# A change to a kernel

A Trainium2 kernel in raw Bass. Each change is traced through the code before it is run; then its result is given, and at the end why.

## The inputs

From the reference program:

~~~python
kernel_name = 'mk_macaron_d1_jaxref_r8_033e99'
~~~

The reference program's inputs, by name, type and shape:

~~~text
L0_attn_x: float32 [4, 1024, 128]
L0_attn_norm1_w: float32 [128]
L0_attn_in_proj_w: float32 [548, 128]
L0_attn_conv_w: float32 [288, 4]
L0_attn_conv_b: float32 [288]
L0_attn_A_log: float32 [4, 16]
L0_attn_dt_bias: float32 [4]
L0_attn_D: float32 [4]
L0_attn_out_proj_w: float32 [128, 256]
L0_attn_norm2_w: float32 [128]
L0_attn_gate_w: float32 [352, 128]
L0_attn_up_w: float32 [352, 128]
L0_attn_down_w: float32 [128, 352]
L0_ffn_sw1: float32 [128, 256]
L0_ffn_sw2: float32 [128, 256]
L0_ffn_sw3: float32 [256, 128]
L0_ffn_ew1: float32 [8, 128, 256]
L0_ffn_ew2: float32 [8, 128, 256]
L0_ffn_ew3: float32 [8, 256, 128]
L0_ffn_rw: float32 [128, 8]
L0_ffn_rb: float32 [8]
~~~

## The kernel

This version passes the check below. Parts that the changes do not touch are left out, as marked.

~~~python
import numpy as np
import concourse.bass as bass
from concourse import mybir
from contextlib import ExitStack
F32 = mybir.dt.float32
F32R = mybir.dt.float32r
U32 = mybir.dt.uint32
I16 = mybir.dt.int16
BF16 = mybir.dt.bfloat16
ALU = mybir.AluOpType
ACT = mybir.ActivationFunctionType
P = 128
TOK = 4096
BT = 512
NB = TOK // BT
TT = BT // P
HID = 256
NE = 8
NT = 2 * TOK // P + NE
NPAIR = NT // 2
STRIDE = TOK + P
DUMMY = NE * STRIDE
ROW = P + 2
XIN = 8
YRING = 4
# ... lines 26 to 31 stand in the diff
SQ = SEQ // BT
DI = 256
NH = 4
DH = DI // NH
DS = 16
TAPS = 4
CH = 32
CT = P // CH
CB = BT // CH
FF = 352
FC = 3
RMS_EPS = 1e-6
IN_COLS = 2 * DI + 2 * DS + NH
ROUND = 1.5 * 2 ** 23
TWO_PI = 6.283185
LARGEST = 5e34
C_NORM1, C_NORM2, C_CONVB, C_CONVBC, C_ALOG, C_DTB, C_D, C_OFFC, C_OFFB, C_TAPBC = 0, 1, 2, 4, 5, 6, 7, 9, 10, 11
NCOL = 15
ARENA = 9219
class Steps:
    def __init__(self, eng, sem, per, turn):
        self.eng, self.sem, self.per, self.turn, self.k = eng, sem, per, turn, 0
    def step(self, instruction):
        self.k += 1
        instruction.then_inc(self.sem, 1)
    def settle(self):
        self.eng.wait_ge(self.sem, self.turn * self.per + self.k)
    def close(self):
        assert self.k == self.per, (self.k, self.per)
class Own:
# ... lines 62 to 68 left out
def macaron(nc, A, out):
    ctx = ExitStack()
    with ctx:
# ... lines 72 to 93 left out
        w_raw = part(0, [P, NE, 2 * HID])
# ... lines 95 to 100 left out
        w_shared = sb("w_shared", [P, 2 * HID])
        w_shared_down = sb("w_shared_down", [P, 2, P])
        up_hi = sb("up_hi", [P, NE, 2 * HID], F32R)
        up_lo = sb("up_lo", [P, NE, 2 * HID], F32R)
# ... lines 105 to 120 left out
        y_in = (rows.rearrange("p t c -> p (t c)")[:, 0:4 * TT * 2 * P].rearrange("p (r t c) -> p r t c", r=4, t=TT),
                arena[:, 0:NB * TT * 2 * P].rearrange("p (r t c) -> p r t c", r=NB, t=TT))
        xt = sb("xt", [P, 2, BT])
        xt_at = (xt[:, 0, :], xt[:, 1, :], xt_more[:, 0, :], xt_more[:, 1, :])
# ... lines 125 to 135 left out
        share = sb("share", [P, 2, TOK // P])
# ... lines 137 to 150 left out
        ps_a = ps("ps_a", [P, 2, BT])
        ps_b = ps("ps_b", [P, 2, BT])
        ps_go = ps("ps_go", [P, 2, BT])
        ps_tr = ps("ps_tr", [P, 2, BT])
        ps_pair = (ps_a, ps_b)
        ps_d, ps_k = ps_go[:, 0, :], ps_go[:, 1, :]
        ps_t, ps_r = ps_tr[:, 0, :], ps_tr[:, 1, :]
        ps_turn = (ps_k, ps_t, ps_r)
# ... lines 159 to 231 left out
        banks = [pair[:, k, :] for pair in (ps_a, ps_b, ps_go, ps_tr) for k in range(2)]
# ... lines 233 to 242 left out
        block_in = [sem(f"block_in{i}") for i in range(NB)]
# ... lines 244 to 264 left out
        xt_ready = sem("xt_ready")
# ... lines 266 to 276 left out
        b_ps_ready = sem("b_ps_ready")
# ... lines 278 to 280 left out
        shared_added = sem("shared_added")
# ... lines 282 to 290 left out
        hid_e_done = sem("hid_e_done")
        ht_ps_ready = sem("ht_ps_ready")
        ht_ready = sem("ht_ready")
        y_ps_ready = sem("y_ps_ready")
        answer_ready = sem("answer_ready")
        combined = sem("combined")
        second_scaled = sem("second_scaled")
        own_dve = sem("own_dve")
        own_pool = sem("own_pool")
        wm_in = sem("wm_in")
        conv_in = sem("conv_in")
        col_in = sem("col_in")
        mixer_const = sem("mixer_const")
        mixer_const_act = sem("mixer_const_act")
        mixer_const_dve = sem("mixer_const_dve")
        features_clear = sem("features_clear")
        (amv_ready, arstd_ready, zn_ready, zt_ps_ready, zt_ready, bc_ps_ready, dt_ps_ready, silu_bc_done,
         bct_ps_ready, bc_n2_ready, bc_norm_ready, bcn_ready, rep_ps_ready, softplus_parts, dt_ready, theta_ready,
         inv_ready, decay_args_ready, decays_ready, angle_in_ready, turns_ready, phase_c_ready, phase_b_ready,
         sine_c_done, sine_b_done, cf_ready, cfs_ready, bf_ready, cfx_ready, tm_ps_ready, tm_ready, gram_ps_ready,
         gram_ready, ds_ps_ready, state_ready, o_ps_ready, y_ready, mix_ps_ready, hmv_ready, hr_ready, hn_ready,
         hnt_ps_ready, hnt_ready, gate_ps_ready, up_ps_ready, silu_g_done, hf_ready, ffn_ps_ready, mixer_done,
         dt_read, oy_ready, chunk_logs_ready, hb_ready, state_clear, own_act, own_dve_front, own_pool_pre,
         own_pool_refs) = (sem("m_" + n) for n in (
            "amv", "arstd", "zn", "zt_ps", "zt", "bc_ps", "dt_ps", "silu_bc", "bct_ps", "bc_n2", "bc_norm", "bcn",
            "rep_ps", "softplus", "dt", "theta", "inv", "decay_args", "decays", "angle_in", "turns", "phase_c",
            "phase_b", "sine_c", "sine_b", "cf", "cfs", "bf", "cfx", "tm_ps", "tm", "gram_ps", "gram", "ds_ps",
            "state", "o_ps", "y", "mix_ps", "hmv", "hr", "hn", "hnt_ps", "hnt", "gate_ps", "up_ps", "silu_g", "hf",
            "ffn_ps", "mixer_done", "dt_read", "oy", "chunk_logs", "hb", "state_clear", "own_act", "own_dve_front",
            "own_pool_pre", "own_pool_refs"))
# ... lines 321 to 326 stand in the diff
        def do(work, block, *which):
            if block:
                work(*block, *which)
        def early(block):
            return block if block and SQ * block[0] + block[1] < EARLY else None
        def not_last(block):
            return block if block and SQ * block[0] + block[1] < NB - 1 else None
        def in_order(body):
            for n in range(-8, NB + 9):
                body(lambda k: (((n + k) // SQ, (n + k) % SQ) if 0 <= n + k < NB else None))
        ROUTE_CONST = 9
        MIXER_CONST = 18
        def table(engine, tensor, at, n, top_value):
            return nc.values_load_multi_w_load_instructions(
                tensor[0:1, at:at + n], engines=[engine], min_val=0, max_val=top_value,
                skip_runtime_bounds_check_because="computed on the chip from counts that the shapes bound")[1]
        block = ctx.enter_context(nc.Block())
        @block.sync
        def _(sp):
            xv = A["L0_attn_x"].rearrange("b (t p) d -> p (b t) d", p=P)
            for n in range(NB):
                sp.dma_start(x[:, n * TT:(n + 1) * TT, :], xv[:, n * TT:(n + 1) * TT, :]).then_inc(block_in[n], 16)
                if n == 0:
                    sp.dma_start(rw[:, :], A["L0_ffn_rw"]).then_inc(small_in, 16)
                    sp.dma_start(rb[:, :], A["L0_ffn_rb"].rearrange("(a e) -> a e", a=1).broadcast_to([P, NE])).then_inc(small_in, 16)
                if n == 3:
                    sp.dma_start(w_shared[:, 0:HID], A["L0_ffn_sw1"]).then_inc(shared_in, 16)
                    sp.dma_start(w_shared[:, HID:2 * HID], A["L0_ffn_sw2"]).then_inc(shared_in, 16)
                    sp.dma_start(w_shared_down[:, :, :], A["L0_ffn_sw3"].rearrange("(k p) d -> p k d", p=P)).then_inc(shared_in, 16)
            for n in range(2):
                es = slice(4 * n, 4 * n + 4)
                sp.dma_start(w_raw[:, es, 0:HID], A["L0_ffn_ew1"][es].rearrange("e d h -> d e h")).then_inc(experts_in[n], 16)
                sp.dma_start(w_raw[:, es, HID:], A["L0_ffn_ew2"][es].rearrange("e d h -> d e h")).then_inc(experts_in[n], 16)
            for e in range(NE):
                sp.dma_start(w_down_e[:, e, :, :],
                             A["L0_ffn_ew3"][e].rearrange("(k p) d -> p k d", p=P)).then_inc(experts_down_in, 16)
            sp.dma_start(taps_in.rearrange("p k c -> p (k c)"),
                         A["conv_taps"].broadcast_to([P, TAPS * (DI + 2 * DS)])).then_inc(conv_in, 16)
            sp.dma_start(columns_in, A["in_proj_t"]).then_inc(conv_in, 16)
            sp.dma_start(col[:, :], A["columns"]).then_inc(col_in, 16)
            sp.dma_start(w_z[:, :], A["in_proj_t"][:, 0:DI]).then_inc(wm_in, 16)
            sp.dma_start(w_out[:, :, :], A["out_proj_t"].rearrange("(k p) d -> p k d", p=P)).then_inc(wm_in, 16)
            sp.dma_start(w_gate[:, :], A["gate_t"]).then_inc(wm_in, 16)
            sp.dma_start(w_up[:, :], A["up_t"]).then_inc(wm_in, 16)
            sp.dma_start(w_down[:, 0:2, :], A["down_t"][0:2 * P].rearrange("(k p) d -> p k d", p=P)).then_inc(wm_in, 16)
            sp.dma_start(w_down[0:FF - 2 * P, 2, :], A["down_t"][2 * P:FF]).then_inc(wm_in, 16)
            sp.wait_ge(route_const, ROUTE_CONST)
            sp.dma_start(xs[DUMMY:DUMMY + P, :], fill[:, :]).then_inc(fill_stored, 16)
            sp.wait_ge(fill_stored, 16)
            yv = ys.rearrange("(n p t k) d -> n p t (k d)", n=NB, p=P, k=2)
            ov = out.rearrange("b (t p) d -> p (b t) d", p=P)
            for call in range(2):
                sp.wait_ge(pads_ready, call + 1)
                pads = table(mybir.EngineType.SP, pad_row, 0, NE, DUMMY - P)
                for e in range(NE):
                    sp.dma_start(xs[bass.ds(pads[e], P), :], fill[:, :]).then_inc(pads_stored, 16)
                sp.wait_ge(tiles_ready, call + 1)
# ... lines 384 to 390 stand in the diff
                    if i >= XIN:
                        sp.wait_ge(t_ps_ready, call * NPAIR + (i - XIN) // 2 + 1)
                        sp.wait_ge(dest_ready, call * NPAIR + (i - XIN) // 2 + 1)
                    sp.dma_start(x_tiles[:, i % XIN, :], xs[bass.ds(at[i], P), :]).then_inc(tile_in[i % XIN], 16)
                for r in range(YRING):
                    sp.wait_ge(y_stored[r], 32 * (NPAIR // YRING) * (call + 1))
                ring = BACK[call]
                for n in range(NB):
                    if n >= ring:
                        sp.wait_ge(combined, call * NB + n - ring + 1)
                    sp.dma_start(y_in[call][:, n % ring, :, :], yv[n]).then_inc(block_in[n], 16)
            for n in range(NB):
                sp.wait_ge(combined, NB + n + 1)
                sp.dma_start(ov[:, n * TT:(n + 1) * TT, :], x[:, n * TT:(n + 1) * TT, :]).then_inc(out_stored, 16)
            sp.wait_ge(out_stored, 16 * NB)
        def pool_mixer_const(pool):
            m = mixer_const
            pool.memset(restart[:, :, :], 1.0).then_inc(m, 1)
            pool.memset(restart_small[:, :, :], 1.0).then_inc(m, 1)
            pool.memset(causal[:, :, :, :], 1.0).then_inc(m, 1)
            pool.memset(own_head[:, :], 1.0).then_inc(m, 1)
            pool.memset(halo_zero[:, :], 0.0).then_inc(m, 1)
            pool.memset(gram[:, :, :, :, :], 0.0).then_inc(m, 1)
            pool.memset(half8[:, :], 0.5).then_inc(m, 1)
            pool.memset(phase[:, 0, 0:1], 0.0).then_inc(m, 1)
            pool.memset(pow_in[:, 0:1], float(np.e)).then_inc(m, 1)
            pool.wait_ge(col_in, 16)
            pool.tensor_scalar(pow_in[:, 1:2], col[:, C_ALOG:C_ALOG + 1], 0.5, None, ALU.mult).then_inc(m, 1)
            pool.tensor_scalar(pow_in[:, 2:3], col[:, C_ALOG:C_ALOG + 1], -0.5, None, ALU.mult).then_inc(m, 1)
            pool.wait_ge(m, 11)
# ... lines 421 to 585 left out
        def pool_rstd(pool, own, turn, blocks=1):
# ... lines 587 to 591 left out
        def pool_scatter(pool, turn, which=range(2 * TT)):
# ... lines 593 to 603 left out
        def pool_answers(pool, call, p):
            pair = call * NPAIR + p
            pool.wait_ge(dest_ready, pair + 1)
            pool.wait_ge(answer_ready, pair + 1)
# ... lines 608 to 612 left out
        def pool_ffn(pool, own, call):
# ... lines 614 to 628 left out
            for p in range(NPAIR):
# ... lines 630 to 641 left out
        def act_mixer_const(act):
            act.wait_ge(conv_in, 32)
            act.activation(w_dt.rearrange("p (h c) -> p h c", h=NH),
                           columns_in[:, IN_COLS - NH:].rearrange("p (h a) -> p h a", a=1).broadcast_to([P, NH, 2 * DS]),
                           ACT.Copy).then_inc(mixer_const_act, 1)
            act.activation(w_bc[:, :], columns_in[:, 2 * DI:2 * DI + 2 * DS], ACT.Copy).then_inc(mixer_const_act, 1)
        def act_mixer(act):
# ... lines 649 to 654 left out
            def z_norm(b, q):
# ... lines 656 to 658 left out
                for t in range(TT):
                    r = act.activation(zn[:, t, :], x_tile(b, q, t), ACT.Identity, bias=offset[:, n % 4, 0, t:t + 1],
                                       scale=azr[:, n % 4, t:t + 1])
                r.then_inc(zn_ready, 1)
            def h_start(b, q):
# ... lines 664 to 667 left out
                for t in range(TT):
                    r = act.activation(hb[:, t, :], x_tile(b, q, t), ACT.Identity, bias=offset[:, n % 4, 1, t:t + 1],
                                       scale=arstd[:, n % 4, t:t + 1])
                r.then_inc(hb_ready, 1)
            def zt_copy(b, q):
# ... lines 673 to 681 left out
                halo_own.step(act.activation(zt[:, 0:TAPS - 1], halo, ACT.Copy))
                halo_own.settle()
                halo_own.step(act.activation(zt[:, TAPS - 1:], pb["zt"], ACT.Copy, scale=col[:, C_NORM1:C_NORM1 + 1]))
# ... lines 685 to 695 left out
            def bc_copy(b, q):
# ... lines 697 to 699 left out
                act.activation(bc_raw[:, :], pb["bc"][:, 0:TAPS - 1 + P], ACT.Copy).then_inc(bc_raw_ready, 1)
# ... lines 701 to 711 left out
            def softplus_exp(b, q):
                own.settle()
                own.step(act.activation(t0[q], t0[q], ACT.Exp, scale=-1.0))
# ... lines 715 to 717 left out
            def theta(b, q):
                n = SQ * b + q
                act.wait_ge(dt_ready, n + 1)
                step(act.activation(t0[q], t1[q], ACT.Square, scale=root_a[:, :]))
                act.activation(t2[q], t1[q], ACT.Copy, scale=root_a[:, :])
                act.activation(t3[q], t0[q], ACT.Ln, bias=1.0).then_inc(theta_ready, 1)
            def root(b, q):
# ... lines 725 to 727 left out
                own.step(act.activation(t4[q], t3[q], ACT.Exp, scale=0.5))
# ... lines 729 to 731 left out
            def inverse_exp(b, q):
                own.settle()
                act.activation(t4[q], t4[q], ACT.Exp, scale=-1.0).then_inc(inv_ready, 1)
            def decays(b, q):
                n = SQ * b + q
                act.wait_ge(decay_args_ready, n + 1)
                act.activation(decay[:, q, :, :], decay[:, q, :, :], ACT.Exp, scale=-0.5).then_inc(decays_ready, 1)
# ... lines 739 to 741 left out
                act.activation(cfs[:, q, :], t5, ACT.Exp, scale=-0.5).then_inc(decays_ready, 1)
                act.activation(t0[q], t0[q], ACT.Exp, scale=0.5).then_inc(decays_ready, 1)
            def arctan(b, q):
# ... lines 745 to 747 left out
                act.activation(t2[q], t2[q], ACT.Copy, scale=float(1 / np.pi)).then_inc(turns_ready, 1)
            def sine_c(b, q):
                n = SQ * b + q
                act.wait_ge(phase_c_ready, n + 1)
                act.activation(t6[q], t6[q], ACT.Sin, scale=TWO_PI).then_inc(sine_c_done, 1)
            def sine_b(b, q):
                n = SQ * b + q
                act.wait_ge(phase_b_ready, n + 1)
                act.activation(t3[q], t3[q], ACT.Sin, scale=TWO_PI).then_inc(sine_b_done, 1)
            def tm_copy(b, q, k):
# ... lines 758 to 761 left out
                act.activation(tm[:, k % 2, :], pb["tm"][k][:, 0:DI + P], ACT.Copy).then_inc(tm_ready, 1)
            def hnt_copy(b, q):
# ... lines 764 to 766 left out
                act.activation(hnt, pb["hnt"], ACT.Copy, scale=col[:, C_NORM2:C_NORM2 + 1]).then_inc(hnt_ready, 1)
# ... lines 768 to 773 left out
            def c_places(b, q):
# ... lines 775 to 778 left out
                for h in range(NH):
                    rows_of = slice(h * CH, (h + 1) * CH)
                    act.activation(cfx[rows_of].rearrange("p t (j h c) -> p t j h c", j=CT, h=NH)[:, :, :, h, :],
                                   t6[q][rows_of].rearrange("p (t j c) -> p t j c", t=TT, j=CT), ACT.Copy).then_inc(cfx_ready, 1)
# ... lines 783 to 793 left out
                do(silu_gate, at(-8), 0)
                do(silu_gate, at(-8), 1)
                do(c_places, at(-6))
                do(silu_gate, at(-8), 2)
                do(silu_u, at(-5), 1)
                do(silu_u, at(-5), 0)
                do(silu_z, at(-5), 0)
                do(silu_bc, at(-5))
                do(tm_copy, at(-6), 0)
                do(silu_z, at(-5), 1)
                do(tm_copy, at(-6), 1)
                do(arctan, at(-5))
                do(zt_copy, at(-4))
                do(decays, at(-5))
                do(route_copy, early(at(-9)))
                do(dt_parts, at(-4))
                do(softplus_exp, at(-4))
                do(tm_copy, at(-6), 2)
                do(softplus_ln, at(-4))
                do(z_norm, at(-3))
                do(tm_copy, at(-6), 3)
                do(bc_copy, at(-4))
            in_order(body)
        def act_w_hi(act, e):
            act.wait_ge(experts_in[e // 4], 32)
            act.activation(up_hi[:, e, :], w_raw[:, e, :], ACT.Copy).then_inc(w_hi_ready, 1)
        def act_route_xt(act, n, answers):
            act.wait_ge(rx_ps_ready, n + 1)
            if n:
                act.wait_ge(logits_ps_ready, NB + n)
# ... lines 824 to 832 stand in the diff
            if step >= 2:
                act.wait_ge(hid_done, step - 1)
            act.activation(silu_a[:, k, :], ps_a[:, k, :], ACT.Silu).then_inc(silu_done, 1)
        def act_tanh(act, call):
            act.wait_ge(gap_ready, NB * (call + 1))
            act.activation(gap_tanh[:, :], gap[:, :], ACT.Tanh, scale=0.5).then_inc(tanh_ready, 1)
        def act_split(act, call, p):
            pair = call * NPAIR + p
            act.wait_ge(t_ps_ready, pair + 1)
            if pair >= 2:
                act.wait_ge(up_e_ps_ready, pair - 1)
            act.activation(xt_hi[:, p % 2, :], ps_tiles(p), ACT.Copy).then_inc(hi_ready, 1)
        def act_silu_e(act, call, p):
            pair = call * NPAIR + p
            act.wait_ge(up_e_ps_ready, pair + 1)
            if pair >= 2:
                act.wait_ge(hid_e_done, pair - 1)
            act.activation(silu_a[:, p % 2, :].rearrange("p (j h) -> p j h", j=2), ps_pair[p % 2][:, :, 0:HID],
                           ACT.Silu).then_inc(silu_e_done, 1)
        def act_hid_t(act, call, p):
            pair = call * NPAIR + p
            act.wait_ge(ht_ps_ready, pair + 1)
            if pair >= 2:
                act.wait_ge(y_ps_ready, pair - 1)
            act.activation(hid_t[:, p % 2, :], ps_d, ACT.Copy).then_inc(ht_ready, 1)
        def act_finish(act):
            for n in range(NB):
                act.wait_ge(block_in[n], 16 * 3)
                for t in range(TT):
                    second = y_in[1][:, n, t, P:2 * P]
                    r = act.activation(second, second, ACT.Copy, scale=share[:, 1, n * TT + t:n * TT + t + 1])
                r.then_inc(second_scaled, 1)
        def act_ffn(act):
            act_xt(act, 0)
            act_xt(act, 1)
            act.wait_ge(shared_in, 48)
            act.activation(w_shared_down[:, :, :], w_shared_down[:, :, :], ACT.Copy, scale=0.5).then_inc(shared_down_ready, 1)
            for n in range(NB + 1):
                if n:
                    act_silu(act, n - 1, 0)
                if n + 2 < NB:
                    act_xt(act, n + 2)
                if n:
                    act_silu(act, n - 1, 1)
                if n < NB:
                    act_w_hi(act, n)
            act_mixer_const(act)
            act_experts(act, 0)
# ... lines 881 to 894 stand in the diff
            act_split(act, call, 1)
            for p in range(-1, NPAIR):
                if p + 1 < NPAIR:
                    act_silu_e(act, call, p + 1)
                if p >= 0:
                    act_hid_t(act, call, p)
                if p + 3 < NPAIR:
                    act_split(act, call, p + 3)
        @block.scalar
        def _(act):
            act_ffn(act)
# ... lines 906 to 911 stand in the diff
            for k in range(TAPS):
                r = dve.tensor_tensor(w_tap[:, k, :], taps_in[:, k, 0:DI], columns_in[:, DI:2 * DI], ALU.mult)
            r.then_inc(mixer_const_dve, 1)
        def dve_mixer(dve, combine, ffn_own):
            own = Own(dve, own_dve_front)
            def step(instruction):
                own.step(instruction)
                own.settle()
            def chunks(t):
                return t.rearrange("p (c n) -> p c n", c=CB)
            def tile_chunks(t):
                return t.rearrange("p (t j c) -> p t j c", t=TT, j=CT)
            def flat(small):
                return small[:, :, :].rearrange("p t j -> p (t j)")
            def spread(small):
                return small.rearrange("p (c a) -> p c a", a=1).broadcast_to([P, CB, CH])
            def x_block(b, q):
                return x[:, (b * SQ + q) * TT:(b * SQ + q + 1) * TT, :]
            def combined_block(b, q):
                combine(SQ * b + q)
            def stats_of(b, q):
                n = SQ * b + q
                dve.wait_ge(combined, n + 1)
                for t in range(TT):
                    r = dve.bn_stats(astats[:, t, :], x[:, n * TT + t, :])
                step(r)
                after(dve, arstd_ready, n - 3)
                for t in range(TT):
                    r = dve.bn_aggr(amv[:, n % 4, t, :], astats[:, t, :])
                r.then_inc(amv_ready, 1)
# ... lines 942 to 1159 left out
        def dve_route(dve, own, turn, answers=ps_r):
# ... lines 1161 to 1186 left out
        def dve_places(dve, own, turn, answers=ps_k):
# ... lines 1188 to 1227 left out
        def dve_hid(dve, turn, k):
            step = 2 * turn + k
            dve.wait_ge(silu_done, step + 1)
            dve.wait_ge(b_ps_ready, step + 1)
            if turn >= 2:
                dve.wait_ge(down_ps_ready, turn - 1)
            dve.tensor_tensor(hid[:, turn % 2, k, :], silu_a[:, k, :], ps_b[:, k, :], ALU.mult).then_inc(hid_done, 1)
        def dve_shared(dve, turn):
            n = turn % NB
            dve.wait_ge(down_ps_ready, turn + 1)
            dve.tensor_tensor(x[:, block_tiles(n), :], x[:, block_tiles(n), :],
                              ps_d.rearrange("p (t d) -> p t d", t=TT), ALU.add).then_inc(shared_added, 1)
        def dve_gates(dve, own, call):
            dve.wait_ge(tanh_ready, call + 1)
            own.step(dve.tensor_scalar(share[:, 0, :], gap_tanh[:, :], 0.25, 0.25, ALU.mult, ALU.add))
            own.step(dve.tensor_scalar(share[:, 1, :], gap_tanh[:, :], -0.25, 0.25, ALU.mult, ALU.add))
        def dve_split(dve, call, p):
            pair = call * NPAIR + p
# ... lines 1246 to 1254 left out
        def dve_hid_e(dve, call, p):
            pair = call * NPAIR + p
# ... lines 1257 to 1259 left out
            dve.tensor_tensor(hid[:, p % 2, 0, :].rearrange("p (j h) -> p j h", j=2),
                              silu_a[:, p % 2, :].rearrange("p (j h) -> p j h", j=2), ps_pair[p % 2][:, :, HID:],
                              ALU.mult).then_inc(hid_e_done, 1)
        def dve_answer(dve, call, p):
            pair = call * NPAIR + p
            dve.wait_ge(y_ps_ready, pair + 1)
            if p >= YRING:
                dve.wait_ge(y_stored[p % YRING], 32 * (call * (NPAIR // YRING) + p // YRING))
            dve.tensor_copy(y_out[:, p % YRING, :, :], ps_answers(p).rearrange("p (j d) -> p j d", j=2)).then_inc(answer_ready, 1)
        def dve_combine(dve, own, call, n):
            dve.wait_ge(block_in[n], 16 * (call + 2))
            for k in range(2):
                for t in range(TT):
                    at = n * TT + t
                    r = dve.scalar_tensor_tensor(x[:, at, :], y_in[call][:, n % BACK[call], t, k * P:(k + 1) * P], share[:, k, at:at + 1],
# ... lines 1275 to 1279 left out
        def dve_finish(dve, own, n):
            dve.wait_ge(block_in[n], 16 * 3)
            for t in range(TT):
                at = n * TT + t
                r = dve.scalar_tensor_tensor(x[:, at, :], y_in[1][:, n, t, 0:P], share[:, 0, at:at + 1], x[:, at, :], ALU.mult, ALU.add)
            own.step(r)
            own.settle()
            dve.wait_ge(second_scaled, n + 1)
            dve.tensor_tensor(x[:, block_tiles(n), :], x[:, block_tiles(n), :], y_in[1][:, n, :, P:2 * P], ALU.add).then_inc(combined, 1)
        def dve_ffn(dve, own):
            def arrived(n):
                dve.wait_ge(block_in[n], 16)
# ... lines 1292 to 1301 left out
            for m in (2, 3):
                arrived(m)
                dve_stats(dve, own, m)
            dve_route(dve, own, 1)
            arrived(4)
            dve_stats(dve, own, 4)
            dve_places(dve, own, 1)
            for m in range(5, NB):
                arrived(m)
                dve_stats(dve, own, m)
            dve_norm(dve, 2)
            dve_w_lo(dve, 0)
            for n in range(1, NB + 2):
                if n + 2 < NB:
                    dve_norm(dve, n + 2)
                if n + 1 < NB:
                    dve_route(dve, own, n + 1)
                if n <= NB:
                    dve_hid(dve, n - 1, 0)
                if n + 1 < NB:
                    dve_places(dve, own, n + 1)
                if n + 2 == NB:
                    dve_tiles(dve, own, 0)
                if n <= NB:
                    dve_hid(dve, n - 1, 1)
                if n >= 2:
                    dve_shared(dve, n - 2)
                if n < NB:
                    dve_w_lo(dve, n)
            dve_mixer_const(dve)
# ... lines 1332 to 1343 stand in the diff
                if n:
                    dve_shared(dve, NB + n - 1)
                if n < NB - EARLY:
                    dve_route(dve, own, NB + EARLY + n)
# ... lines 1348 to 1353 stand in the diff
            dve_split(dve, call, 1)
            for p in range(-1, NPAIR + 1):
                if p + 1 < NPAIR:
                    dve_hid_e(dve, call, p + 1)
                if p >= 1:
                    dve_answer(dve, call, p - 1)
                if p + 3 < NPAIR:
                    dve_split(dve, call, p + 3)
            own.settle()
        @block.vector
        def _(dve):
            own = Own(dve, own_dve)
            dve_ffn(dve, own)
# ... lines 1367 to 1372 stand in the diff
            pe.wait_ge(mixer_const_dve, 1)
            pe.wait_ge(mixer_const_act, 2)
            pe.wait_ge(wm_in, 96)
        def pe_mixer(pe):
            def transposes(target, source):
                for t in range(TT):
                    r = pe.transpose(target[:, t * P:(t + 1) * P], source(t), ident[:, :])
                return r
            def projected(target, weights, taps):
                for k in range(taps):
                    shift = k if taps > 1 else TAPS - 1
                    r = pe.matmul(target, weights(k), zt[:, shift:shift + BT], start=(k == 0), stop=(k == taps - 1))
                return r
            def z_features(b, q):
                n = SQ * b + q
                pe.wait_ge(zn_ready, n + 1)
                after(pe, zt_ready, 2 * (n - 1) + 2)
                after(pe, gram_ready, TT * (n - 2) + 1)
                transposes(pb["zt"], lambda t: zn[:, t, :]).then_inc(zt_ps_ready, 1)
            def project_dt(b, q):
                n = SQ * b + q
                pe.wait_ge(zt_ready, 2 * n + 2)
                after(pe, silu_u_done[1], n)
                after(pe, state_ready, TT * (n - 2) + 1)
                projected(pb["dt"], lambda tap: w_dt, 1).then_inc(dt_ps_ready, 1)
            def project_u(b, q, k):
                n = SQ * b + q
                pe.wait_ge(zt_ready, 2 * n + 2)
                if k == 0:
                    after(pe, silu_u_done[0], n)
# ... lines 1403 to 1624 left out
        def pe_xt(pe, turn):
            pe.wait_ge(rows_ready, turn + 1)
            after(pe, xt_ready, turn)
            for t in range(TT):
                r = pe.transpose(ps_t[:, t * P:(t + 1) * P], rows[:, turn % NB * TT + t, 0:P], ident[:, :])
            r.then_inc(xt_ps_ready, 1)
        def pe_route_xt(pe, n, answers):
            pe.wait_ge(rows_ready, NB + n + 1)
            for t in range(TT):
                r = pe.transpose(answers[:, t * P:(t + 1) * P], rows[:, n * TT + t, 0:P], ident[:, :])
            r.then_inc(rx_ps_ready, 1)
        def pe_route_logits(pe, n, answers):
            pe.wait_ge(rx_ready, n + 1)
            for t in range(TT):
                r = pe.matmul(answers[:, t * NE:(t + 1) * NE], xr[:, t * P:(t + 1) * P], rw[:, :], start=True, stop=True)
            r.then_inc(logits_ps_ready, 1)
        def pe_logits(pe, turn):
            pe.wait_ge(xt_ready, turn + 1)
            after(pe, logits_read, turn)
            for t in range(TT):
                r = pe.matmul(ps_r[:, t * NE:(t + 1) * NE], xt_at[turn % 4][:, t * P:(t + 1) * P], rw[:, :], start=True, stop=True)
            r.then_inc(logits_ps_ready, 1)
        def pe_rank(pe, turn, answers=ps_k):
            pe.wait_ge(chosen_ready, turn + 1)
            m = chosen[:, turn % 2, :]
            pe.matmul(answers[:, 0:TT * NE], earlier[:, :], m, start=True, stop=False)
            for t in range(1, TT):
                pe.matmul(answers[:, t * NE:TT * NE], ones[:, :], m[:, 0:(TT - t) * NE], start=False, stop=(t == TT - 1))
            for t in range(TT):
                r = pe.matmul(answers[:, TT * NE:TT * NE + NE], ones[:, :], m[:, t * NE:(t + 1) * NE],
                              start=(t == 0), stop=(t == TT - 1))
            r.then_inc(rank_ps_ready, 1)
        def pe_up(pe, turn, k):
            step = 2 * turn + k
# ... lines 1659 to 1667 stand in the diff
            after(pe, shared_added, turn)
            for t in range(TT):
                for k in range(2):
                    r = pe.matmul(ps_d[:, t * P:(t + 1) * P], hid[:, turn % 2, k, t * P:(t + 1) * P], w_shared_down[:, k, :],
                                  start=(k == 0), stop=(k == 1))
            r.then_inc(down_ps_ready, 1)
        def pe_tiles_t(pe, call, p):
            pair = call * NPAIR + p
            if p >= 5:
                pe.wait_ge(answer_ready, pair - 4)
            for j in range(2):
                i = 2 * p + j
                pe.wait_ge(tile_in[i % XIN], 16 * ((call * NT + i) // XIN + 1))
                r = pe.transpose(ps_tiles(p)[:, j * P:(j + 1) * P], x_tiles[:, i % XIN, 0:P], ident[:, :])
            r.then_inc(t_ps_ready, 1)
        def pe_up_e(pe, call, p, which):
            pair = call * NPAIR + p
            pe.wait_ge(lo_ready, pair + 1)
            after(pe, hid_e_done, pair - 1)
            for j in range(2):
                hi = up_hi[:, bass.ds(which[2 * p + j], 1), :].rearrange("p a h -> p (a h)")
                lo = up_lo[:, bass.ds(which[2 * p + j], 1), :].rearrange("p a h -> p (a h)")
                target = ps_pair[p % 2][:, j, :]
                mine = slice(j * P, (j + 1) * P)
                pe.matmul(target, xt_hi[:, p % 2, mine], hi, start=True, stop=False)
                pe.matmul(target, xt_hi[:, p % 2, mine], lo, start=False, stop=False)
                r = pe.matmul(target, xt_lo[:, p % 2, mine], hi, start=False, stop=True)
            r.then_inc(up_e_ps_ready, 1)
        def pe_hid_t(pe, call, p):
            pair = call * NPAIR + p
# ... lines 1698 to 1704 left out
        def pe_down_e(pe, call, p, which):
            pair = call * NPAIR + p
            pe.wait_ge(ht_ready, pair + 1)
            if p + 2 >= NPAIR:
                pe.wait_ge(answer_ready, pair - 2)
# ... lines 1710 to 1714 left out
                                  start=(k == 0), stop=(k == 1))
            r.then_inc(y_ps_ready, 1)
        def pe_ffn(pe):
            pe_xt(pe, 0)
            pe.wait_ge(small_in, 32)
            pe_logits(pe, 0)
            pe_xt(pe, 1)
            pe.wait_ge(rank_const, 3)
            pe_rank(pe, 0)
            for n in range(NB + 1):
                if n + 1 < NB:
                    pe_logits(pe, n + 1)
                if n == 1:
                    pe.wait_ge(shared_in, 48)
                    pe.wait_ge(shared_down_ready, 1)
                if n:
                    pe_up(pe, n - 1, 0)
                if n + 1 < NB:
                    pe.wait_ge(rank_read, n + 1)
                    pe_rank(pe, n + 1)
                if n + 2 < NB:
                    pe_xt(pe, n + 2)
                if n:
                    pe_up(pe, n - 1, 1)
                if n >= 2:
                    pe_down(pe, n - 2)
            pe_down(pe, NB - 1)
            pe_experts(pe, 0)
        def pe_ffn_again(pe):
            pe.wait_ge(mixer_done, NB)
# ... lines 1745 to 1753 stand in the diff
                    pe_route_xt(pe, late, ps_t)
# ... lines 1755 to 1777 stand in the diff
            pe_tiles_t(pe, call, 0)
            pe_tiles_t(pe, call, 1)
            for p in range(-1, NPAIR + 1):
                if p + 1 < NPAIR:
                    if p >= 0 and 2 * (p + 1) % GROUP == 0:
                        which += list(table(mybir.EngineType.PE, tile_w, 2 * (p + 1), min(GROUP, NT - 2 * (p + 1)), NE - 1))
                    pe_up_e(pe, call, p + 1, which)
                if 0 <= p < NPAIR:
                    pe_hid_t(pe, call, p)
                if p >= 1:
                    pe_down_e(pe, call, p - 1, which)
                if p + 3 < NPAIR:
                    pe_tiles_t(pe, call, p + 3)
        @block.tensor
        def _(pe):
            pe.wait_ge(ident_ready, 3)
            pe_ffn(pe)
# ... lines 1795 to 1800 stand in the diff
    from concourse.bass_utils import run_bass_kernel_spmd as run
    arrays = laid_out(inputs)
    nc = bacc.Bacc("TRN2", target_bir_lowering=False, num_devices=1)
    A = {n: nc.dram_tensor("in_" + n, a.shape, mybir.dt.from_np(a.dtype), kind="ExternalInput").ap()
         for n, a in arrays.items()}
    out = nc.dram_tensor("out", _OUT_SHAPE, F32, kind="ExternalOutput").ap()
    macaron(nc, A, out)
    r = run(nc, [{"in_" + n: a for n, a in arrays.items()}], core_ids=[0])
    return r.results[0]["out"]
def laid_out(inputs):
    get = {n: np.ascontiguousarray(a) for n, a in inputs.items()}
    m = {n[8:]: a for n, a in get.items() if n.startswith("L0_attn_")}
    arrays = {n: a for n, a in get.items() if n.startswith("L0_ffn_")}
    arrays["L0_attn_x"] = m["x"]
    arrays["in_proj_t"] = np.ascontiguousarray(m["in_proj_w"].T)
    arrays["out_proj_t"] = np.ascontiguousarray(m["out_proj_w"].T)
    arrays["gate_t"] = np.ascontiguousarray(m["gate_w"].T)
    arrays["up_t"] = np.ascontiguousarray(m["up_w"].T)
    arrays["down_t"] = np.ascontiguousarray(m["down_w"].T)
    arrays["conv_taps"] = np.ascontiguousarray(m["conv_w"].T).reshape(1, TAPS * (DI + 2 * DS))
    col = np.zeros((P, NCOL), np.float32)
    col[:, C_NORM1] = m["norm1_w"]
    col[:, C_NORM2] = m["norm2_w"]
    col[:, C_CONVB:C_CONVB + 2] = m["conv_b"][0:DI].reshape(2, P).T
    col[:, C_CONVBC] = np.tile(m["conv_b"][DI:], TT)
    col[:, C_TAPBC:C_TAPBC + TAPS] = np.tile(m["conv_w"][DI:], (TT, 1))
    col[:, C_ALOG] = np.repeat(m["A_log"][:, None, :], 2, axis=1).reshape(P)
    col[:, C_DTB] = np.repeat(m["dt_bias"], 2 * DS)
    col[:, C_D:C_D + 2] = np.repeat(m["D"], DH).reshape(2, P).T
    part = (np.arange(P) // DS) % 2
# ... lines 1831 to 1834 left out
~~~

## The check

Each version is built for the chip and then run in the instruction-level simulator with its race detector on. The run must end, and the outputs must be finite and agree with the reference within bounds. A version can fail by a data race, a semaphore race, a deadlock, NaN or inf, wrong values, a read of memory that it has not written, or a refusal by the build. The simulator fills memory that was never written with NaN and refuses most reads of bytes that still belong to an earlier tile.

## Change 1, to the kernel above

~~~diff
--- before.py
+++ after.py
@@ -26,6 +26,8 @@
 GROUP = 16
 EARLY = 5
 BACK = (4, NB)
+LATE = 3
+AHEAD = NB - LATE
 LN_EPS = 1e-5
 NSEQ = 4
 SEQ = TOK // NSEQ
@@ -321,6 +323,8 @@
         u_ps_ready, z_ps_ready, silu_u_done, silu_z_done = ([sem(f"m_{n}{k}") for k in range(2)] for n in ("u_ps", "z_ps", "silu_u", "silu_z"))
         (bc_raw_ready, bc_conv_ready, bc_rep_ready, logs_ready, h_added, rep_c_read, rep_b_read, mix_read) = (
             sem("m_" + n) for n in ("bc_raw", "bc_conv", "bc_rep", "logs", "h_added", "rep_c_read", "rep_b_read", "mix_read"))
+        def xt_slot(turn):
+            return xt_at[turn % 4 if turn < NB + AHEAD else turn % 2]
         def after(eng, semaphore, value):
             if not (isinstance(value, int) and value <= 0):
                 eng.wait_ge(semaphore, value)
@@ -384,7 +388,7 @@
                 at = list(table(mybir.EngineType.SP, row_at, 0, GROUP, DUMMY))
                 sp.wait_ge(pads_stored, 16 * NE * (call + 1))
                 sp.wait_ge(scattered, 16 * 2 * TOK // P * (call + 1))
-                sp.wait_ge(b_ps_ready, 2 * NB * (call + 1))
+                sp.wait_ge(b_ps_ready, 2 * (NB, NB + AHEAD)[call])
                 for i in range(NT):
                     if i and i % GROUP == 0:
                         at += list(table(mybir.EngineType.SP, row_at, i, min(GROUP, NT - i), DUMMY))
@@ -824,9 +828,11 @@
             act.activation(xr[:, :], answers, ACT.Copy).then_inc(rx_ready, 1)
         def act_xt(act, turn):
             act.wait_ge(xt_ps_ready, turn + 1)
-            if turn >= 4:
+            if turn >= NB + AHEAD:
+                act.wait_ge(b_ps_ready, 2 * (turn - 1))
+            elif turn >= 4:
                 act.wait_ge(b_ps_ready, 2 * (turn - 3))
-            act.activation(xt_at[turn % 4], ps_t, ACT.Copy).then_inc(xt_ready, 1)
+            act.activation(xt_slot(turn), ps_t, ACT.Copy).then_inc(xt_ready, 1)
         def act_silu(act, turn, k):
             step = 2 * turn + k
             act.wait_ge(a_ps_ready, step + 1)
@@ -881,14 +887,22 @@
         def act_ffn_again(act):
             act_xt(act, NB)
             act_xt(act, NB + 1)
-            for n in range(NB):
+            for n in range(AHEAD):
                 act_silu(act, NB + n, 0)
                 if EARLY + n < NB:
                     act_route_xt(act, EARLY + n, ps_t)
                 act_silu(act, NB + n, 1)
+                if n + 2 < AHEAD:
+                    act_xt(act, NB + n + 2)
+            act_experts(act, 1)
+        def act_late(act):
+            act_xt(act, NB + AHEAD)
+            act_xt(act, NB + AHEAD + 1)
+            for n in range(AHEAD, NB):
+                act_silu(act, NB + n, 0)
+                act_silu(act, NB + n, 1)
                 if n + 2 < NB:
                     act_xt(act, NB + n + 2)
-            act_experts(act, 1)
         def act_experts(act, call):
             act_tanh(act, call)
             act_split(act, call, 0)
@@ -906,6 +920,7 @@
             act.wait_ge(mixer_const, MIXER_CONST)
             act_mixer(act)
             act_ffn_again(act)
+            act_late(act)
             act_finish(act)
         def dve_mixer_const(dve):
             dve.wait_ge(conv_in, 32)
@@ -1332,12 +1347,12 @@
             dve_experts(dve, own, 0)
         def dve_ffn_again(dve, own):
             dve.wait_ge(mixer_done, NB)
-            for n in range(NB + 1):
-                if n < NB:
+            for n in range(AHEAD + 1):
+                if n < AHEAD:
                     dve_hid(dve, NB + n, 0)
                 if 1 <= n <= NB - EARLY:
                     dve_places(dve, own, NB + EARLY + n - 1)
-                if n < NB:
+                if n < AHEAD:
                     dve_hid(dve, NB + n, 1)
                 if n == 0:
                     dve_norm(dve, NB + NB - 1)
@@ -1348,6 +1363,12 @@
                 if n == NB - EARLY:
                     dve_tiles(dve, own, 1)
             dve_experts(dve, own, 1)
+        def dve_late(dve, n):
+            for k in range(2):
+                if n < NB:
+                    dve_hid(dve, NB + n, k)
+            if n > AHEAD:
+                dve_shared(dve, NB + n - 1)
         def dve_experts(dve, own, call):
             dve_gates(dve, own, call)
             dve_split(dve, call, 0)
@@ -1367,6 +1388,8 @@
             dve_mixer(dve, lambda n: dve_combine(dve, own, 0, n), own)
             dve_ffn_again(dve, own)
             for n in range(NB):
+                if AHEAD + n <= NB:
+                    dve_late(dve, AHEAD + n)
                 dve_finish(dve, own, n)
         def pe_mixer_const(pe):
             pe.wait_ge(mixer_const, MIXER_CONST)
@@ -1659,9 +1682,9 @@
             if step >= 2:
                 pe.wait_ge(silu_done, step - 1)
                 pe.wait_ge(hid_done, step - 1)
-            pe.matmul(ps_a[:, k, :], w_shared[:, k * P:(k + 1) * P], xt_at[turn % 4], start=True,
+            pe.matmul(ps_a[:, k, :], w_shared[:, k * P:(k + 1) * P], xt_slot(turn), start=True,
                       stop=True).then_inc(a_ps_ready, 1)
-            pe.matmul(ps_b[:, k, :], w_shared[:, HID + k * P:HID + (k + 1) * P], xt_at[turn % 4], start=True,
+            pe.matmul(ps_b[:, k, :], w_shared[:, HID + k * P:HID + (k + 1) * P], xt_slot(turn), start=True,
                       stop=True).then_inc(b_ps_ready, 1)
         def pe_down(pe, turn):
             pe.wait_ge(hid_done, 2 * turn + 2)
@@ -1745,9 +1768,9 @@
             pe.wait_ge(rank_read, NB + EARLY)
             pe_xt(pe, NB)
             pe_xt(pe, NB + 1)
-            for n in range(NB + 1):
+            for n in range(AHEAD + 1):
                 late = EARLY + n
-                if n < NB:
+                if n < AHEAD:
                     pe_up(pe, NB + n, 0)
                 if late < NB:
                     pe.wait_ge(xt_ready, NB + n + 2)
@@ -1755,23 +1778,34 @@
                 if 0 <= n - 1 < NB - EARLY:
                     pe.wait_ge(rank_read, NB + late - 1)
                     pe_rank(pe, NB + late - 1)
-                if n < NB:
+                if n < AHEAD:
                     pe_up(pe, NB + n, 1)
                 if late < NB:
                     pe.wait_ge(logits_read, NB + late)
                     pe_route_logits(pe, late, ps_r)
-                if n + 2 < NB:
+                if n + 2 < AHEAD:
                     if late < NB:
                         pe.wait_ge(rx_ready, late + 1)
                     pe_xt(pe, NB + n + 2)
                 if n:
                     pe_down(pe, NB + n - 1)
             pe_experts(pe, 1)
+        def pe_late(pe):
+            pe.wait_ge(answer_ready, 2 * NPAIR)
+            pe_xt(pe, NB + AHEAD)
+            pe_xt(pe, NB + AHEAD + 1)
+            for n in range(AHEAD, NB + 1):
+                for k in range(2):
+                    if n < NB:
+                        pe_up(pe, NB + n, k)
+                if n + 2 < NB:
+                    pe_xt(pe, NB + n + 2)
+                if n > AHEAD:
+                    pe_down(pe, NB + n - 1)
         def pe_experts(pe, call):
-            first = call * NB
             pe.wait_ge(which_ready, call + 1)
             which = list(table(mybir.EngineType.PE, tile_w, 0, GROUP, NE - 1))
-            pe.wait_ge(shared_added, first + NB)
+            pe.wait_ge(shared_added, (NB, NB + AHEAD)[call])
             if call == 0:
                 pe.wait_ge(w_lo_ready, NE)
                 pe.wait_ge(experts_down_in, 16 * NE)
@@ -1795,6 +1829,7 @@
             pe_mixer_const(pe)
             pe_mixer(pe)
             pe_ffn_again(pe)
+            pe_late(pe)
 _OUT_SHAPE = (NSEQ, SEQ, P)
 def kernel(**inputs):
     import concourse.bacc as bacc
~~~

### Trace

1. The diff, hunk by hunk.
 - Constants: LATE = 3, AHEAD = 5, next to NB = 8 and EARLY = 5.
 - `xt_slot(turn)`: slots turn % 4 below turn 13, turn % 2 from 13 on (buffers xt and xt_more).
 - SP, call 1: the wait on b_ps_ready before the tile loads drops from 32 to 26.
 - `act_xt`: new b_ps_ready wait for turns 13 to 15; destination is `xt_slot`.
 - `act_ffn_again` runs turns 8 to 12; new `act_late` runs 13 to 15, placed between `act_ffn_again` and `act_finish`.
 - `dve_ffn_again` runs turns 8 to 12; new `dve_late(n)` is called inside the finish loop.
 - `pe_up` reads `xt_slot`; `pe_ffn_again` stops at turn 12; new `pe_late` runs after the experts.
 - `pe_experts` waits shared_added at 13 in call 1.

2. Slot reuse. Turns 8 to 12 use slots 0, 1, 2, 3, 0. Turn 13 takes slot 1, last read by turn 9, whose second up matmul brings b_ps_ready to 20; the wait is 2 * 12 = 24. Turn 14 takes slot 0, last read by turn 12 (26); the wait is 26. Turn 15 takes slot 1, last read by turn 13 (28); the wait is 28. Each write follows its last reader.

3. Does PE read a slot before ACT has filled it? `pe_up` itself has no xt_ready wait.
 - Turn 12 no longer has a `pe_xt(13)` ahead of it. `pe_up(12, 0)` is step 24 and waits silu_done 23, which is silu(11, 0). ACT issues `act_xt(12)` in trip n = 2, before silu(11, 0) in trip 3, and the Trainium skill states that ScalarE's queue is strict FIFO. The original turn 15 was covered in the same manner.
 - For turn 13, `pe_xt(14)` waits xt_ready 14. For turn 14, `pe_xt(15)` waits 15. For turn 15, silu_done 29 is silu(14, 0), issued after `act_xt(15)`. These close.

4. Shortened loops. PE trips n = 0 to 5: `late < NB` holds for n = 0, 1, 2, with xt_ready waits 10, 11, 12, which come from turns 9, 10, 11. Rank trips are n = 1 to 3. `pe_down(NB + n - 1)` ends at turn 12 in trip 5. DVE trips 0 to 5 keep places at n = 1 to 3 and tiles at n = 3, and end with shared(12), so shared_added reaches 13. That matches `(NB, NB + AHEAD)[1]` = 13, and b_ps_ready reaches 2 * 13 = 26 for SP. No early wait is starved.

5. PSUM banks on entry to `pe_late`. `pe.wait_ge(answer_ready, 2 * NPAIR)` holds PE until DVE has copied every expert answer of call 1. ps_a and ps_b of the last two pairs were read by `act_silu_e` and `dve_hid_e` before their answers could exist, and ps_d by `act_hid_t` before ht_ready. Reuse of ps_t, ps_a, ps_b and ps_d is therefore ordered. The aliasing of xt_more with other buffers is in left-out lines; the late turns use only `xt`, a separate `sb` tensor.

6. The late part, as three queues. ACT, from the printed order:
 xt(13), xt(14), silu(13,0), silu(13,1), xt(15), silu(14,0), silu(14,1), silu(15,0), silu(15,1), then all of `act_finish`.
 DVE, from `if AHEAD + n <= NB: dve_late(dve, AHEAD + n)` followed by `dve_finish(dve, own, n)`:
 - n = 0: late(5) gives hid(13,0), hid(13,1); then finish(0).
 - n = 1: late(6) gives hid(14,0), hid(14,1), shared(13); then finish(1).
 - n = 2: late(7) gives hid(15,0), hid(15,1), shared(14); then finish(2).
 - n = 3: late(8) gives shared(15); then finish(3).
 PE: xt(13), xt(14), up(13,·), xt(15), up(14,·), down(13), up(15,·), down(14), down(15).

7. Can ACT reach the end of `act_late` while DVE is in finish(0)? `act_silu` contains `act.wait_ge(hid_done, step - 1)`. hid_done is 26 after turn 12 and 28 after late(5).
 - silu(13,0), step 26, needs 25; silu(13,1) needs 26: met.
 - silu(14,0), step 28, needs 27; silu(14,1), step 29, needs 28: met by late(5).
 - silu(15,0), step 30, needs 29. The 29th increment is hid(14,0), the first instruction of late(6), which lies behind finish(0) on the DVE queue.

8. What finish(0) needs. `dve_finish` has `dve.wait_ge(second_scaled, n + 1)`, so it needs 1. The printed increment of second_scaled is `r.then_inc(second_scaled, 1)` in `act_finish`, whose first trip stands after the whole of `act_late` in the scalar block. ACT is stopped at silu(15,0), before it. DVE therefore waits for second_scaled 1, and ACT waits for hid_done 29, which sits behind that DVE wait.

9. Could another engine break the cycle? PE `up(15,0)` waits `hid_done` at step - 1 = 29 as well, so PE stops too, after down(13). Pool and SP increment neither semaphore in the printed lines, and hid_done is incremented only by `dve_hid`. Reordering is unavailable, because each engine's stream takes its waits in program order. In the earlier code DVE issued every hid ahead of the finish loop, so the finish pairing had no such loop.

10. Remaining places. `dve_shared(13)` writes x block 5 well before finish(5), with settles in between, but the run never gets there. down(14) needs shared_added 14, also behind finish(0). SP waits for combined 9 (NB + 1), which finish(0) would supply, so the output stores never start.

11. Weighing: slots, banks and the shortened counts hold on the printed lines. The cycle of ACT at hid_done 29 and DVE at second_scaled 1 is fixed by program order and arises on every schedule. No certain fault precedes it. The forecast is that the run stops in the first finish trip with the engines waiting on each other.

Verdict before the run: it deadlocks (chance of passing: 3 in 100).

### Result

The version deadlocked.

~~~text
DeadlockException: Deadlock detected!
simulate(): machine quiescent with 14 timeline(s) still parked — deadlock:
  Core 0: DVE waits for ACT, ACT waits for PE, PE waits for DVE.
  Core 0: DVE is stuck at I-8166 (TensorTensor, kernel.py:1303): second_scaled (Sem172) is 0 and must be >= 1. ACT I-4933 (Activation, kernel.py:869) would add 1, but comes 7 instructions after I-4924, where ACT is stuck; 7 more instructions would add to it.
  Core 0: ACT is stuck at I-4924 (EventSemaphore, just before kernel.py:841): a_ps_ready (Sem151) is 30 and must be >= 31. PE I-15512 (Matmult, kernel.py:1685) would add 1, but PE is stuck at it; 1 more instruction would add to it.
  Core 0: PE is stuck at I-15512 (Matmult, kernel.py:1685): hid_done (Sem154) is 28 and must be >= 29. DVE I-8170 (TensorTensor, kernel.py:1249) would add 1, but comes 2 instructions after I-8166, where DVE is stuck; 3 more instructions would add to it.
  Core 0: SP is stuck at I-1516 (DMACopy, kernel.py:408): combined (Sem171) is 8 and must be >= 9. DVE I-8166 (TensorTensor, kernel.py:1303) would add 1, but DVE is stuck at it; 7 more instructions would add to it.
  Core 0: PL is stuck at I-15552 (EventSemaphore, just after kernel.py:614): barrier_Pool_Activation_PE_DVE_SP_gather (Sem96) is 0 and must be >= 4. SP I-15549 (Drain, just after kernel.py:40
~~~

## Trying a fix

Steps 7 to 9 found it: DVE I-8166 lacks second_scaled 1; PE I-15512 lacks hid_done 29 and holds ACT I-4924 at a_ps_ready 31. The repair must place each `act_finish` block before the silus that depend on DVE passing it; interleaving ACT keeps DVE's overlap.

~~~diff
--- before.py
+++ after.py
@@ -862,6 +862,6 @@
                 act.wait_ge(y_ps_ready, pair - 1)
             act.activation(hid_t[:, p % 2, :], ps_d, ACT.Copy).then_inc(ht_ready, 1)
-        def act_finish(act):
-            for n in range(NB):
+        def act_finish(act, blocks):
+            for n in blocks:
                 act.wait_ge(block_in[n], 16 * 3)
                 for t in range(TT):
@@ -904,4 +904,5 @@
                 if n + 2 < NB:
                     act_xt(act, NB + n + 2)
+                act_finish(act, (n - AHEAD,))
         def act_experts(act, call):
             act_tanh(act, call)
@@ -922,5 +923,5 @@
             act_ffn_again(act)
             act_late(act)
-            act_finish(act)
+            act_finish(act, range(LATE, NB))
         def dve_mixer_const(dve):
             dve.wait_ge(conv_in, 32)
~~~

ACT now scales block 0 after silu of turn 13, block 1 after 14 and block 2 after 15, so finish(0) releases hid_done 29 and 30 before turn 15 needs them. second_scaled still totals 8, in order. The block_in waits of 48 need no late turn. The remaining risk is a race in the tail that the deadlock hid, or an alias in left-out lines; turns 13 and 14 already ran clean, so it weighs little. Chance of passing: 88 in 100.

The patched version passed the check.

The run confirms that the cycle is gone and that the tail the deadlock hid passes; the patched version was not run on a chip. It cures the fault and keeps the late turns, but ACT gives up running silu(14,0) ahead of the `block_in[0]` wait. "turns 13 and 14 already ran clean" is false: hid(14,0) and shared(13) had not run. Only block 0 has silus that depend on DVE passing it, so block 0 alone had to move. "must" is too strong: issuing hid(14,0) and hid(14,1) ahead of finish(0) on DVE would also break the ring.

## Why change 1 failed

The rule comes from the code and the message: each engine takes its waits in program order, so an increment placed behind a wait that is never met never arrives. Before the change, DVE issued every hid ahead of the finish loop, so no silu depended on a finish. A chip would hang as well: the Trainium skill's page on debugging hangs lists an unsatisfiable set of semaphore waits as a cause, and no increment here depends on timing.

The trace in hindsight. The forecast of a deadlock was right. Steps 6 to 8 decided it, by setting `dve_late(6)` behind finish(0) and `act_finish` behind `act_late`. Step 8's "ACT waits for hid_done 29" is false, and step 11 repeats it as "ACT at hid_done 29": ACT parks earlier in the same `act_silu`, at its a_ps_ready wait. Step 9 gives PE's wait at 29 correctly, and that wait is the link between ACT and DVE in the ring. Recounted, the slots, the b_ps_ready waits 24, 26 and 28, and the xt_ready waits 10, 11 and 12 hold, and the passing run of the patched version agrees. The first result confirms step 10's SP wait at combined 9. Step 5 leaves xt_more's aliasing to left-out lines.

To carry over. When late work is moved in front of or between the steps of a closing loop shared by several engines, write out each engine's queue and check that no increment which a wait needs stands behind that same wait, directly or through the waits of other engines. Take the waits inside each helper in their printed order, to name the true ring.
